# A change to a kernel

A Trainium2 kernel in Tile for eight cores. Each change is traced through the code before it is run; then its result is given, and at the end why.

## The inputs

From the reference program:

~~~python
kernel_name = 'mk_adaln_d1_jaxref_r4_37875c'
~~~

The reference program's inputs, by name, type and shape, before any split over the cores:

~~~text
L0_attn_x: bfloat16 [8, 1024, 256]
L0_attn_norm_w: bfloat16 [256]
L0_attn_in_proj_w: bfloat16 [1024, 256]
L0_attn_conv_w: bfloat16 [512, 4]
L0_attn_conv_b: bfloat16 [512]
L0_attn_x_proj_w: bfloat16 [48, 512]
L0_attn_dt_proj_w: bfloat16 [512, 16]
L0_attn_dt_proj_b: bfloat16 [512]
L0_attn_A_log: bfloat16 [512, 16]
L0_attn_D: bfloat16 [512]
L0_attn_out_proj_w: bfloat16 [256, 512]
L0_ffn_gate_w: bfloat16 [16, 256]
L0_ffn_ws_in: bfloat16 [256, 256]
L0_ffn_vs_in: bfloat16 [256, 256]
L0_ffn_ws_out: bfloat16 [256, 256]
L0_ffn_e_win: bfloat16 [16, 256, 128]
L0_ffn_e_vin: bfloat16 [16, 256, 128]
L0_ffn_e_wout: bfloat16 [16, 128, 256]
L0_c: bfloat16 [8, 256]
L0_wmod: bfloat16 [256, 1536]
~~~

## The kernel

This version passes the check below. Lines that stand in the diff are not repeated here, as marked.

~~~python
# ... lines 1 to 4 stand in the diff
F32R = mybir.dt.float32r
AL = mybir.AluOpType
# ... lines 7 to 16 stand in the diff
def kernel(tc, ins, outs):
    nc = tc.nc
# ... lines 19 to 51 stand in the diff
        G.dma_start(out=vecs[:, 0:2], in_=I["attn_norm_w"].rearrange("(k p) -> p k", p=128))
        G.dma_start(out=vecs[:, 2:6], in_=I["attn_conv_b"].rearrange("(k p) -> p k", p=128))
        G.dma_start(out=vecs[:, 6:10], in_=I["attn_dt_proj_b"].rearrange("(k p) -> p k", p=128))
        G.dma_start(out=vecs[:, 10:14], in_=I["attn_D"].rearrange("(k p) -> p k", p=128))
        xpw = C([48, 512], BF, "xpw")
        SY.dma_start(out=xpw[:], in_=I["attn_x_proj_w"])
        dpw = C([128, 4, 16], BF, "dpw")
# ... lines 59 to 64 stand in the diff
        SY.dma_start(out=gw[:], in_=I["ffn_gate_w"])
# ... lines 66 to 112 stand in the diff
                for k in range(2):
# ... lines 114 to 131 stand in the diff
            g_ = C([128, 256], F32, nm)
            V.tensor_scalar(sg[:], mod[:, m, :], 0.0, 2.0, AL.is_ge, AL.mult)
            V.tensor_scalar(sg[:], sg[:], -1.0, None, AL.add)
            V.tensor_tensor(g_[:], mod[:, m, :], sg[:], AL.mult)
# ... lines 136 to 169 stand in the diff
            P.transpose(pt[:, k * 16:(k + 1) * 16], gw[:, k * 128:(k + 1) * 128], idb[0:16, 0:16])
        V.tensor_copy(gT[:], pt[:, 0:32].rearrange("p (k m) -> p k m", k=2))
        ow = C([128, 4, 256], F32R, "ow")
        for k in range(4):
            pt = mm(BF, 512)
            for i in range(2):
                P.transpose(pt[:, i * 128:(i + 1) * 128], opw[:, i, k * 128:(k + 1) * 128], idb[:])
            V.tensor_tensor(ow[:, k, :], pt[:, 0:256], ga[:], AL.mult)
        Dd = C([128, 4, 128], F16, "Dd")
        for k in range(4):
# ... lines 180 to 398 stand in the diff
~~~

## The check

Each version is built for the chip and then run in the instruction-level simulator with its race detector on. The run must end, and the outputs must be finite and agree with the reference within bounds. A version can fail by a data race, a semaphore race, a deadlock, NaN or inf, wrong values, a read of memory that it has not written, or a refusal by the build. The simulator fills memory that was never written with NaN and refuses most reads of bytes that still belong to an earlier tile. Tile gives a tile its slot at its first write; tiles of one tag take their slots in the order in which the code first writes them, while other ready work may be reordered; a deadlock over slots is found when the kernel is built.

## Change 1, to the kernel above

~~~diff
--- before.py
+++ after.py
@@ -1,4 +1,5 @@
-from concourse import mybir, bass
+from contextlib import ExitStack
+from concourse import bass, mybir
 BF = mybir.dt.bfloat16
 F32 = mybir.dt.float32
 F16 = mybir.dt.float16
@@ -7,10 +8,12 @@
 AF = mybir.ActivationFunctionType
 ET = mybir.EngineType
 T = 1024
-CHUNKS = [512, 512]
-TMAX = max(CHUNKS)
+CHUNKS = [256, 256, 256, 256]
 NT = T // 128
+FT = 256
 EPS = 1e-5
+BIG = 3e38
+SET_EXP = "natural_log_exp_and_others"
 def input_shard_spec():
     ax = ("core_a", "core_b", "hbm")
     return {"L0_attn_x": (ax, None, None), "L0_c": (ax, None)}
@@ -19,33 +22,34 @@
     V, S_, G, P, SY = nc.vector, nc.scalar, nc.gpsimd, nc.tensor, nc.sync
     out = outs[0]
     I = {k[3:]: v[tuple(slice(None) for _ in v.shape)] for k, v in ins.items()}
-    from contextlib import ExitStack
     es = ExitStack()
     with es:
         const = es.enter_context(tc.tile_pool(name="const", bufs=1))
         wk = es.enter_context(tc.tile_pool(name="wk", bufs=2))
         dram = es.enter_context(tc.tile_pool(name="dram", bufs=1, space=bass.MemoryType.DRAM))
-        psb = es.enter_context(tc.psum_pool(name="psb", bufs=3))
+        psb = es.enter_context(tc.psum_pool(name="psb", bufs=2))
         psy = es.enter_context(tc.psum_pool(name="psy", bufs=1))
-        psm = es.enter_context(tc.psum_pool(name="psm", bufs=4))
+        psm = es.enter_context(tc.psum_pool(name="psm", bufs=3))
         pro_es = ExitStack()
         pro = pro_es.enter_context(tc.tile_pool(name="pro", bufs=1))
-        PRO = {"x_sb", "wmod", "win", "wsc", "h", "mod", "ca1", "gas", "gbs", "ga", "gb", "c3", "junk", "opw", "xpw", "dpw", "alog", "gw", "gbb"}
+        PRO = {"x_sb", "wmod", "win", "h", "mod", "ca1", "ga", "gb", "c3", "junk", "opw", "xpw", "dpw", "alog", "gw", "gbb"}
         def C(shape, dt, name):
             return (pro if name in PRO else const).tile(shape, dt, name=name)
-        late = []
-        def W(shape, dt, name, bufs=2):
-            return (late[0] if late else wk).tile(shape, dt, name=name, tag=name, bufs=bufs)
+        def W(shape, dt, name, bufs=2, pool=None):
+            return (pool or wk).tile(shape, dt, name=name, tag=name, bufs=bufs)
         def mm(dt=F32, cols=512):
             return psm.tile([128, cols], dt, name="mm", tag="mm")
+        c_sb = C([128, 2], BF, "c_sb")
+        SY.dma_start(out=c_sb[:], in_=I["c"][0].rearrange("(k p) -> p k", p=128))
         x_sb = C([128, NT, 256], BF, "x_sb")
-        SY.dma_start(out=x_sb[:], in_=I["attn_x"][0].rearrange("(i p) c -> p i c", p=128))
-        c_sb = C([128, 2], BF, "c_sb")
-        G.dma_start(out=c_sb[:], in_=I["c"][0].rearrange("(k p) -> p k", p=128))
+        xr = I["attn_x"][0].rearrange("(i p) c -> p i c", p=128)
+        SY.dma_start(out=x_sb[:, 0:2, :], in_=xr[:, 0:2, :])
         wmod = C([128, 2, 1536], BF, "wmod")
-        S_.dma_start(out=wmod[:], in_=I["wmod"].rearrange("(k p) n -> p k n", p=128))
+        wmr = I["wmod"].rearrange("(k p) n -> p k n", p=128)
+        SY.dma_start(out=wmod[:, :, 0:512], in_=wmr[:, :, 0:512])
         win = C([128, 8, 256], BF, "win")
-        SY.dma_start(out=win[:], in_=I["attn_in_proj_w"].rearrange("(i p) c -> p i c", p=128))
+        wir = I["attn_in_proj_w"].rearrange("(i p) c -> p i c", p=128)
+        SY.dma_start(out=win[:, 0:4, :], in_=wir[:, 0:4, :])
         cw = C([128, 4, 4], BF, "cw")
         SY.dma_start(out=cw[:], in_=I["attn_conv_w"].rearrange("(i p) k -> p i k", p=128))
         vecs = C([128, 14], BF, "vecs")
@@ -59,6 +63,9 @@
         SY.dma_start(out=dpw[:], in_=I["attn_dt_proj_w"].rearrange("(i p) r -> p i r", p=128))
         alog = C([128, 4, 16], BF, "alog")
         SY.dma_start(out=alog[:], in_=I["attn_A_log"].rearrange("(i p) r -> p i r", p=128))
+        SY.dma_start(out=x_sb[:, 2:8, :], in_=xr[:, 2:8, :])
+        SY.dma_start(out=win[:, 4:8, :], in_=wir[:, 4:8, :])
+        SY.dma_start(out=wmod[:, :, 512:1536], in_=wmr[:, :, 512:1536])
         opw = C([128, 2, 512], BF, "opw")
         SY.dma_start(out=opw[:], in_=I["attn_out_proj_w"].rearrange("(i p) d -> p i d", p=128))
         gw = C([16, 256], BF, "gw")
@@ -66,47 +73,38 @@
         fin = C([128, 18, 2, 128], BF, "fin")
         fvi = C([128, 18, 2, 128], BF, "fvi")
         fout = C([128, 18, 256], BF, "fout")
-        for k in range(2):
-            SY.dma_start(out=fin[:, 0:16, k, :], in_=I["ffn_e_win"][:, k * 128:(k + 1) * 128, :].rearrange("e p h -> p e h"))
-            SY.dma_start(out=fvi[:, 0:16, k, :], in_=I["ffn_e_vin"][:, k * 128:(k + 1) * 128, :].rearrange("e p h -> p e h"))
-            SY.dma_start(out=fin[:, 16:18, k, :], in_=I["ffn_ws_in"][k * 128:(k + 1) * 128, :].rearrange("p (e h) -> p e h", e=2))
-            SY.dma_start(out=fvi[:, 16:18, k, :], in_=I["ffn_vs_in"][k * 128:(k + 1) * 128, :].rearrange("p (e h) -> p e h", e=2))
         SY.dma_start(out=fout[:, 0:16, :], in_=I["ffn_e_wout"].rearrange("e h d -> h e d"))
         SY.dma_start(out=fout[:, 16:18, :], in_=I["ffn_ws_out"].rearrange("(e h) d -> h e d", e=2))
+        for k in range(2):
+            ks = slice(k * 128, (k + 1) * 128)
+            SY.dma_start(out=fin[:, 0:16, k, :], in_=I["ffn_e_win"][:, ks, :].rearrange("e p h -> p e h"))
+            SY.dma_start(out=fin[:, 16:18, k, :], in_=I["ffn_ws_in"][ks, :].rearrange("p (e h) -> p e h", e=2))
+            SY.dma_start(out=fvi[:, 0:16, k, :], in_=I["ffn_e_vin"][:, ks, :].rearrange("e p h -> p e h"))
+            SY.dma_start(out=fvi[:, 16:18, k, :], in_=I["ffn_vs_in"][ks, :].rearrange("p (e h) -> p e h", e=2))
         id32 = C([128, 128], F32, "id32")
         G.memset(id32[:], 0.0)
         G.affine_select(out=id32[:], in_=id32[:], compare_op=AL.not_equal, fill=1.0, base=0,
                         pattern=[[-1, 128]], channel_multiplier=1)
-        idr = C([128, 128], F32R, "idr")
-        V.tensor_copy(idr[:], id32[:])
         id16 = C([128, 128], F16, "id16")
         V.tensor_copy(id16[:], id32[:])
         idb = C([128, 128], BF, "idb")
         V.tensor_copy(idb[:], id32[:])
-        idx16 = C([128, 128, 16], F16, "idx16")
-        V.tensor_copy(idx16[:], id32[:].unsqueeze(2).to_broadcast([128, 128, 16]))
-        vec = C([128, 14], F32, "vec")
-        V.tensor_copy(vec[:], vecs[:])
         epst = C([128, 1], F32, "epst")
         V.memset(epst[:], EPS)
-        eng = tc.manual_schedule(engines={ET.Activation})
-        es.enter_context(eng)
+        act_es = ExitStack()
+        act_es.enter_context(tc.manual_schedule(engines={ET.Activation}))
         csil = C([128, 2], F32, "csil")
         S_.activation(csil[:], c_sb[:], AF.Silu)
-        A = C([128, 4, 16], F32, "A")
-        S_.activation(A[:], alog[:], AF.Exp)
-        V.tensor_scalar(A[:], A[:], -1.0, None, AL.mult)
         c3 = C([128, 2, 3, 128], BF, "c3")
-        ctmp = C([128, 2], F32, "ctmp")
-        rem = csil
+        ctmp = C([128, 2, 2], F32, "ctmp")
+        rem = csil[:]
         for j in range(3):
-            for k in range(2):
-                V.tensor_copy(c3[:, k, j, :], rem[:, k:k + 1].to_broadcast([128, 128]))
+            V.tensor_copy(c3[:, :, j, :], rem.unsqueeze(2).to_broadcast([128, 2, 128]))
             if j < 2:
-                V.tensor_tensor(ctmp[:] if j == 0 else ctmp[:], rem[:], c3[:, :, j, 0], AL.subtract)
-                rem = ctmp
+                V.tensor_tensor(ctmp[:, j, :], rem, c3[:, :, j, 0], AL.subtract)
+                rem = ctmp[:, j, :]
         mod = C([128, 6, 256], F32, "mod")
-        for n in range(3):
+        def mod_rows(n):
             pm = mm()
             i = 0
             for j in range(3):
@@ -114,18 +112,219 @@
                     P.matmul(pm[:], c3[:, k, j, :], wmod[:, k, n * 512:(n + 1) * 512], start=(i == 0), stop=(i == 5))
                     i += 1
             V.tensor_copy(mod[:, 2 * n:2 * n + 2, :], pm[:].rearrange("p (a b) -> p a b", a=2))
+        def rstd(dst, src, scale):
+            S_.activation(dst, src, AF.Ln, bias=epst[:, 0:1], scale=scale)
+            S_.activation(dst, dst, AF.Exp, scale=-0.5)
+        st = C([128, NT, 6], F32, "st")
+        mv = C([128, NT, 2], F32, "mv")
+        rs = C([128, NT], F32, "rs")
+        ss = C([128, NT], F32, "ss")
+        rr = C([128, NT], F32, "rr")
+        h = C([128, NT, 256], F32, "h")
+        junk = C([128, 256], BF, "junk")
+        ca1 = C([128, 256], F32, "ca1")
+        def ln1_stats(lo, hi):
+            for i in range(lo, hi):
+                V.bn_stats(st[:, i, :], x_sb[:, i, :])
+                V.bn_aggr(mv[:, i, :], st[:, i, :])
+            rstd(rs[:, lo:hi], mv[:, lo:hi, 1], 1.0)
+        def ln1_h(lo, hi, eng):
+            for i in range(lo, hi):
+                V.tensor_scalar(h[:, i, :], x_sb[:, i, :], mv[:, i, 0:1], rs[:, i:i + 1], AL.subtract, AL.mult)
+                eng.tensor_tensor(h[:, i, :], h[:, i, :], ca1[:], AL.mult)
+                eng.tensor_tensor(h[:, i, :], h[:, i, :], mod[:, 0, :], AL.add)
+        def ln1_rr(lo, hi):
+            for i in range(lo, hi):
+                S_.activation(junk[:], h[:, i, :], AF.Square, accum_out=ss[:, i:i + 1])
+            rstd(rr[:, lo:hi], ss[:, lo:hi], 1.0 / 256)
+        S_.preload_act_table_set(SET_EXP)
+        mod_rows(0)
+        ln1_stats(0, 2)
+        V.tensor_scalar(ca1[:], mod[:, 1, :], 1.0, None, AL.add)
+        ln1_h(0, 2, V)
+        ln1_rr(0, 2)
+        vec = C([128, 14], F32, "vec")
+        V.tensor_copy(vec[:], vecs[:])
+        cwf = C([128, 4, 4], F32, "cwf")
+        V.tensor_copy(cwf[:], cw[:])
+        wxi = C([128, 2, 4, 512], F16, "wxi")
+        wz = C([128, 2, 512], BF, "wz")
+        ev = 0
+        for k in range(4):
+            wsc = pro.tile([128, 4, 256], F16, name="wsc", tag="wsc", bufs=2)
+            for et in range(4):
+                V.tensor_scalar(wsc[:, et, :], win[:, et, :], cwf[:, et, k:k + 1], None, AL.mult)
+            for ck in range(2):
+                pt = mm(F16, 512)
+                for et in range(4):
+                    P.transpose(pt[:, et * 128:(et + 1) * 128], wsc[:, et, ck * 128:(ck + 1) * 128], id16[:])
+                (V.tensor_copy if ck else S_.copy)(wxi[:, ck, k, :], pt[:])
+        hT = C([128, 2, 3 + T], F16, "hT")
+        V.memset(hT[:, :, 0:3], 0.0)
+        def hT_tile(i):
+            hr = W([128, 256], F32, "hr")
+            V.tensor_scalar(hr[:], h[:, i, :], rr[:, i:i + 1], None, AL.mult)
+            pt = mm()
+            for ck in range(2):
+                P.transpose(pt[:, ck * 128:(ck + 1) * 128], hr[:, ck * 128:(ck + 1) * 128], id32[:])
+            S_.activation(hT[:, 0, 3 + i * 128:3 + (i + 1) * 128], pt[:, 0:128], AF.Copy, scale=vec[:, 0:1])
+            V.tensor_scalar(hT[:, 1, 3 + i * 128:3 + (i + 1) * 128], pt[:, 128:256], vec[:, 1:2], None, AL.mult)
+        A = C([128, 4, 16], F32, "A")
+        S_.activation(A[:], alog[:], AF.Exp)
+        V.tensor_scalar(A[:], A[:], -1.0, None, AL.mult)
+        idx16 = C([128, 128, 16], F16, "idx16")
+        V.tensor_copy(idx16[:], id16[:].unsqueeze(2).to_broadcast([128, 128, 16]))
+        xpT = C([128, 4, 48], BF, "xpT")
+        pt = mm(BF, 512)
+        for k in range(4):
+            P.transpose(pt[:, k * 128:k * 128 + 48], xpw[:, k * 128:(k + 1) * 128], idb[0:48, 0:48])
+        V.tensor_copy(xpT[:], pt[:].rearrange("p (k m) -> p k m", k=4)[:, :, 0:48])
+        dpT = C([16, 512], BF, "dpT")
+        pt = mm(BF, 512)
+        for k in range(4):
+            P.transpose(pt[0:16, k * 128:(k + 1) * 128], dpw[:, k, :], idb[:])
+        V.tensor_copy(dpT[:], pt[0:16, :])
+        for ck in range(2):
+            pt = mm(BF, 512)
+            for et in range(4):
+                P.transpose(pt[:, et * 128:(et + 1) * 128], win[:, 4 + et, ck * 128:(ck + 1) * 128], idb[:])
+            V.tensor_copy(wz[:, ck, :], pt[:])
+        carry = C([128, 4, 16], F32, "carry")
+        cdram = dram.tile([16, T], F16, name="cdram")
+        wdram = dram.tile([16, T], BF, name="wdram")
+        every = [dram.tile([8, FT, 256], BF, name="every%d" % j) for j in range(T // FT)]
+        class Ch:
+            pass
+        def pre(ci):
+            d = chs[ci]
+            t0, tcn = d.t0, d.tcn
+            n = tcn // 128
+            def CT(shape, dt, name):
+                return W(shape, dt, name, 2)
+            d.u = CT([128, 4, tcn], F16, "u")
+            d.sz = CT([128, 4, tcn], F16, "sz")
+            d.dg = CT([128, n, 128, 16], F16, "dg")
+            d.dl = CT([128, 4, tcn], F32, "dl")
+            d.duT = CT([128, n, 512], F16, "duT")
+            if ci == 0:
+                for i in range(n):
+                    hT_tile(i)
+            per = 512 // tcn
+            def conv_bank(ms):
+                pu = mm()
+                first = True
+                for j, m in enumerate(ms):
+                    for k in range(4):
+                        for ck in range(2):
+                            P.matmul(pu[:, j * tcn:(j + 1) * tcn], wxi[:, ck, k, m * 128:(m + 1) * 128], hT[:, ck, t0 + k:t0 + k + tcn],
+                                     start=first, stop=(m == ms[-1] and k == 3 and ck == 1))
+                            first = False
+                def act():
+                    for j, m in enumerate(ms):
+                        S_.activation(d.u[:, m, :], pu[:, j * tcn:(j + 1) * tcn], AF.Silu, bias=vec[:, 2 + m:3 + m])
+                return act
+            def z_bank(ms):
+                pz = mm()
+                first = True
+                for j, m in enumerate(ms):
+                    for ck in range(2):
+                        P.matmul(pz[:, j * tcn:(j + 1) * tcn], wz[:, ck, m * 128:(m + 1) * 128], hT[:, ck, 3 + t0:3 + t0 + tcn],
+                                 start=first, stop=(m == ms[-1] and ck == 1))
+                        first = False
+                def act():
+                    S_.activation(d.sz[:, ms[0]:ms[-1] + 1, :], pz[:].rearrange("p (m t) -> p m t", t=tcn), AF.Silu)
+                return act
+            groups = [list(range(m, m + per)) for m in range(0, 4, per)]
+            jobs = [(conv_bank, g) for g in groups] + [(z_bank, g) for g in groups]
+            acts = []
+            for ji, (f, g) in enumerate(jobs):
+                acts.append(f(g))
+                yield
+                if len(acts) == 3 or ji == len(jobs) - 1:
+                    for a in acts:
+                        a()
+                    acts = []
+                    if ji < len(jobs) - 1 and ci > 0:
+                        S_.preload_act_table_set(SET_EXP)
+                    yield
+            S_.preload_act_table_set(SET_EXP)
+            px = mm()
+            for k in range(4):
+                P.matmul(px[0:48, 0:tcn], xpT[:, k, :], d.u[:, k, :], start=(k == 0), stop=(k == 3))
+            dtT = W([16, FT], F16, "dtT", 1)
+            S_.copy(dtT[:, 0:tcn], px[0:16, 0:tcn])
+            Ct = W([48, FT], F16, "Ct", 1)
+            S_.copy(Ct[32:48, 0:tcn], px[32:48, 0:tcn])
+            SY.dma_start(out=cdram[:, t0:t0 + tcn], in_=Ct[32:48, 0:tcn])
+            yield
+            pb = mm()
+            for i in range(n):
+                for k in range(4):
+                    P.matmul(pb[:, i * 16:(i + 1) * 16], d.u[:, k, i * 128:(i + 1) * 128], xpT[:, k, 16:32], start=(i == 0 and k == 0), stop=(i == n - 1 and k == 3))
+            Bt = W([128, 4, 16], F16, "Bt")
+            V.tensor_copy(Bt[:, 0:n, :], pb[:, 0:n * 16].rearrange("p (i s) -> p i s", s=16))
+            yield
+            df = W([128, 4], F32, "df")
+            for mp in range(0, 4, 2):
+                pds = []
+                for m in (mp, mp + 1):
+                    pd = mm()
+                    P.matmul(pd[:, 0:tcn], dpT[:, m * 128:(m + 1) * 128], dtT[:, 0:tcn], start=True, stop=True)
+                    e_ = W([128, FT], F32, "e_")
+                    S_.activation(e_[:, 0:tcn], pd[:, 0:tcn], AF.Exp, bias=vec[:, 6 + m:7 + m])
+                    pds.append((m, pd, e_))
+                yield
+                for m, pd, e_ in pds:
+                    V.tensor_scalar(e_[:, 0:tcn], e_[:, 0:tcn], 1e13, None, AL.min)
+                    S_.activation(e_[:, 0:tcn], e_[:, 0:tcn], AF.Ln, bias=1.0)
+                yield
+                for m, pd, e_ in pds:
+                    V.scalar_tensor_tensor(d.dl[:, m, :], pd[:, 0:tcn], vec[:, 6 + m:7 + m], e_[:, 0:tcn], AL.add, AL.max)
+                    du = W([128, FT], F16, "du")
+                    V.tensor_tensor(du[:, 0:tcn], d.dl[:, m, :], d.u[:, m, :], AL.mult)
+                    if ci > 0:
+                        V.tensor_copy(df[:, m:m + 1], d.dl[:, m, 0:1])
+                    V.memset(d.dl[:, m, 0:1], BIG)
+                    pt = mm(F16, 512)
+                    for i in range(n):
+                        P.transpose(pt[:, i * 128:(i + 1) * 128], du[:, i * 128:(i + 1) * 128], id16[:])
+                    S_.copy(d.duT[:, :, m * 128:(m + 1) * 128], pt[:, 0:tcn].rearrange("p (i c) -> p i c", c=128))
+                    if m >= n:
+                        yield
+                    if m < n:
+                        V.tensor_tensor(d.dg[:, m, :, :], idx16[:], Bt[:, m, :].unsqueeze(1).to_broadcast([128, 128, 16]), AL.mult)
+                        yield
+            if ci > 0:
+                d.aC = W([128, 4, 16], F32, "aC")
+                V.tensor_tensor(d.aC[:], A[:], df[:].unsqueeze(2).to_broadcast([128, 4, 16]), AL.mult)
+                S_.activation(d.aC[:], d.aC[:], AF.Exp)
+            yield
+        chs = []
+        t0 = 0
+        for ci, tcn in enumerate(CHUNKS):
+            d = Ch()
+            d.t0, d.tcn, d.ci = t0, tcn, ci
+            chs.append(d)
+            t0 += tcn
+        for _ in pre(0):
+            pass
+        ln1_stats(2, NT)
+        ln1_h(2, NT, G)
+        ln1_rr(2, NT)
+        for i in range(2, NT):
+            hT_tile(i)
+        mod_rows(1)
+        mod_rows(2)
         pc = mm()
         for q in range(4):
             i = 0
             for j in range(3):
                 for k in range(2):
-                    P.matmul(pc[:, q:q + 1], wmod[:, k, 768 + q * 128:768 + (q + 1) * 128], c3[:, k, j, 0:1], start=(i == 0), stop=(i == 5))
+                    P.matmul(pc[:, q:q + 1], wmod[:, k, 768 + q * 128:768 + (q + 1) * 128], c3[:, k, j, 0:1], start=(q == 0 and i == 0), stop=(q == 3 and i == 5))
                     i += 1
         mcol = C([128, 4], F32, "mcol")
         V.tensor_copy(mcol[:], pc[:, 0:4])
         V.tensor_scalar(mcol[:, 2:4], mcol[:, 2:4], 1.0, None, AL.add)
-        ca1 = C([128, 256], F32, "ca1")
-        V.tensor_scalar(ca1[:], mod[:, 1, :], 1.0, None, AL.add)
         gat = []
         for nm, m in (("ga", 2), ("gb", 5)):
             sg = pro.tile([128, 256], F32, name="gsg", tag="gsg", bufs=1)
@@ -136,34 +335,13 @@
             V.scalar_tensor_tensor(g_[:], g_[:], 0.25, sg[:], AL.max, AL.mult)
             gat.append(g_)
         ga, gb = gat
-        cwf = C([128, 4, 4], F32, "cwf")
-        V.tensor_copy(cwf[:], cw[:])
-        wxi = C([128, 2, 4, 512], F16, "wxi")
-        wz = C([128, 2, 512], BF, "wz")
-        for k in range(4):
-            wsc = pro.tile([128, 4, 256], F16, name="wsc", tag="wsc", bufs=2)
-            for et in range(4):
-                V.tensor_scalar(wsc[:, et, :], win[:, et, :], cwf[:, et, k:k + 1], None, AL.mult)
-            for ck in range(2):
-                pt = mm(F16, 512)
-                for et in range(4):
-                    P.transpose(pt[:, et * 128:(et + 1) * 128], wsc[:, et, ck * 128:(ck + 1) * 128], id16[:])
-                (V.tensor_copy if k % 2 else S_.copy)(wxi[:, ck, k, :], pt[:])
-        for ck in range(2):
-            pt = mm(BF, 512)
-            for et in range(4):
-                P.transpose(pt[:, et * 128:(et + 1) * 128], win[:, 4 + et, ck * 128:(ck + 1) * 128], idb[:])
-            V.tensor_copy(wz[:, ck, :], pt[:])
-        xpT = C([128, 4, 48], BF, "xpT")
-        pt = mm(BF, 512)
-        for k in range(4):
-            P.transpose(pt[:, k * 128:k * 128 + 48], xpw[:, k * 128:(k + 1) * 128], idb[0:48, 0:48])
-        V.tensor_copy(xpT[:], pt[:].rearrange("p (k m) -> p k m", k=4)[:, :, 0:48])
-        dpT = C([16, 512], BF, "dpT")
-        pt = mm(BF, 512)
-        for k in range(4):
-            P.transpose(pt[0:16, k * 128:(k + 1) * 128], dpw[:, k, :], idb[:])
-        V.tensor_copy(dpT[:], pt[0:16, :])
+        res = C([128, NT, 256], F16, "res")
+        for i in range(NT):
+            rtmp = pro.tile([128, 256], F32, name="rtmp", tag="rtmp", bufs=2)
+            G.tensor_tensor(rtmp[:], h[:, i, :], ga[:], AL.mult)
+            G.tensor_tensor(res[:, i, :], rtmp[:], x_sb[:, i, :], AL.add)
+        idr = C([128, 128], F32R, "idr")
+        V.tensor_copy(idr[:], id32[:])
         gT = C([128, 2, 16], BF, "gT")
         pt = mm(BF, 512)
         for k in range(2):
@@ -180,219 +358,235 @@
             V.tensor_scalar(Dd[:, k, :], id16[:], vec[:, 10 + k:11 + k], None, AL.mult)
         gbb = C([128, 256], BF, "gbb")
         V.tensor_copy(gbb[:], gb[:])
-        for e in range(18):
-            G.tensor_tensor(fout[:, e, :], fout[:, e, :], gbb[:], AL.mult)
-        def rstd(dst, src, scale):
-            S_.activation(dst, src, AF.Ln, bias=epst[:, 0:1], scale=scale)
-            S_.activation(dst, dst, AF.Exp, scale=-0.5)
-        st = C([128, NT, 6], F32, "st")
-        mv = C([128, NT, 2], F32, "mv")
-        rs = C([128, NT], F32, "rs")
-        for i in range(NT):
-            V.bn_stats(st[:, i, :], x_sb[:, i, :])
-            V.bn_aggr(mv[:, i, :], st[:, i, :])
-        rstd(rs[:], mv[:, :, 1], 1.0)
-        h = C([128, NT, 256], F32, "h")
-        ss = C([128, NT], F32, "ss")
-        junk = C([128, 256], BF, "junk")
-        for i in range(NT):
-            V.tensor_scalar(h[:, i, :], x_sb[:, i, :], mv[:, i, 0:1], rs[:, i:i + 1], AL.subtract, AL.mult)
-            V.tensor_tensor(h[:, i, :], h[:, i, :], ca1[:], AL.mult)
-            V.tensor_tensor(h[:, i, :], h[:, i, :], mod[:, 0, :], AL.add)
-            S_.activation(junk[:], h[:, i, :], AF.Square, accum_out=ss[:, i:i + 1])
-        rr = C([128, NT], F32, "rr")
-        rstd(rr[:], ss[:], 1.0 / 256)
-        res = C([128, NT, 256], F16, "res")
-        for i in range(NT):
-            G.tensor_tensor(res[:, i, :], h[:, i, :], ga[:], AL.mult)
-            G.tensor_tensor(res[:, i, :], res[:, i, :], x_sb[:, i, :], AL.add)
-        hT = C([128, 2, 3 + T], F16, "hT")
-        V.memset(hT[:, :, 0:3], 0.0)
-        for i in range(NT):
-            hr = W([128, 256], F32, "hr")
-            V.tensor_scalar(hr[:], h[:, i, :], rr[:, i:i + 1], None, AL.mult)
-            pt = mm()
-            for ck in range(2):
-                P.transpose(pt[:, ck * 128:(ck + 1) * 128], hr[:, ck * 128:(ck + 1) * 128], id32[:])
-            for ck in range(2):
-                S_.activation(hT[:, ck, 3 + i * 128:3 + (i + 1) * 128], pt[:, ck * 128:(ck + 1) * 128], AF.Copy, scale=vec[:, ck:ck + 1])
-        carry = C([128, 4, 16], F32, "carry")
-        cdram = dram.tile([16, T], F16, name="cdram")
-        wdram = dram.tile([16, T], BF, name="wdram")
-        def pre(t0, tcn):
-            d = {}
-            n = tcn // 128
-            u = W([128, 4, TMAX], F16, "u")
-            sz = W([128, 4, TMAX], F16, "sz", 2)
+        for e in range(0, 18, 6):
+            V.tensor_tensor(fout[:, e:e + 6, :], fout[:, e:e + 6, :], gbb[:].unsqueeze(1).to_broadcast([128, 6, 256]), AL.mult)
+        act_es.close()
+        pro_es.close()
+        L = es.enter_context(tc.tile_pool(name="late", bufs=1, reuse_waits="tile"))
+        def LW(shape, dt, name, bufs=2):
+            return W(shape, dt, name, bufs, L)
+        es.enter_context(tc.manual_schedule(engines={ET.Activation, ET.DVE, ET.PE, ET.Pool}))
+        steps = []
+        for d in chs:
+            gsz = 1024 // d.tcn
+            d.k0 = len(steps)
             for m in range(4):
-                pu = mm()
-                i = 0
-                for k in range(4):
-                    for ck in range(2):
-                        P.matmul(pu[:, 0:tcn], wxi[:, ck, k, m * 128:(m + 1) * 128], hT[:, ck, t0 + k:t0 + k + tcn], start=(i == 0), stop=(i == 7))
-                        i += 1
-                S_.activation(u[:, m, 0:tcn], pu[:, 0:tcn], AF.Silu, bias=vec[:, 2 + m:3 + m])
-            for m in range(4):
-                pz = mm()
-                for ck in range(2):
-                    P.matmul(pz[:, 0:tcn], wz[:, ck, m * 128:(m + 1) * 128], hT[:, ck, 3 + t0:3 + t0 + tcn], start=(ck == 0), stop=(ck == 1))
-                S_.activation(sz[:, m, 0:tcn], pz[:, 0:tcn], AF.Silu)
-            px = mm()
-            for k in range(4):
-                P.matmul(px[0:48, 0:tcn], xpT[:, k, :], u[:, k, 0:tcn], start=(k == 0), stop=(k == 3))
-            dtT = W([16, TMAX], F16, "dtT")
-            V.tensor_copy(dtT[:, 0:tcn], px[0:16, 0:tcn])
-            Ct = W([48, TMAX], F16, "Ct", 1)
-            V.tensor_copy(Ct[32:48, 0:tcn], px[32:48, 0:tcn])
-            SY.dma_start(out=cdram[:, t0:t0 + tcn], in_=Ct[32:48, 0:tcn])
-            Cb = W([128, 16, TMAX], F16, "Cb", 1)
-            for g in range(4):
-                SY.dma_start(out=Cb[:, 4 * g:4 * g + 4, 0:tcn], in_=cdram[4 * g:4 * g + 4, t0:t0 + tcn].unsqueeze(0).to_broadcast([128, 4, tcn]))
-            dg = W([128, TMAX // 128, 128, 16], F16, "dg", 1)
-            for i in range(n):
-                pb = mm()
-                for k in range(4):
-                    P.matmul(pb[:, 0:16], u[:, k, i * 128:(i + 1) * 128], xpT[:, k, 16:32], start=(k == 0), stop=(k == 3))
-                Bt = W([128, 16], F16, "Bt")
-                V.tensor_copy(Bt[:], pb[:, 0:16])
-                V.tensor_tensor(dg[:, i, :, :], idx16[:], Bt[:].unsqueeze(1).to_broadcast([128, 128, 16]), AL.mult)
-            dl = W([128, 4, TMAX], F32, "dl", 1)
-            duT = W([128, TMAX // 128, 512], F16, "duT")
-            for m in range(4):
-                pd = mm()
-                P.matmul(pd[:, 0:tcn], dpT[:, m * 128:(m + 1) * 128], dtT[:, 0:tcn], start=True, stop=True)
-                e_ = W([128, TMAX], F32, "e_")
-                S_.activation(e_[:, 0:tcn], pd[:, 0:tcn], AF.Exp, bias=vec[:, 6 + m:7 + m])
-                V.tensor_scalar(e_[:, 0:tcn], e_[:, 0:tcn], 1e13, None, AL.min)
-                S_.activation(e_[:, 0:tcn], e_[:, 0:tcn], AF.Ln, bias=1.0)
-                V.scalar_tensor_tensor(dl[:, m, 0:tcn], pd[:, 0:tcn], vec[:, 6 + m:7 + m], e_[:, 0:tcn], AL.add, AL.max)
-                du = W([128, TMAX], F16, "du")
-                V.tensor_tensor(du[:, 0:tcn], dl[:, m, 0:tcn], u[:, m, 0:tcn], AL.mult)
-                pt = mm(F16, 512)
-                for i in range(n):
-                    P.transpose(pt[:, i * 128:(i + 1) * 128], du[:, i * 128:(i + 1) * 128], id16[:])
-                V.tensor_copy(duT[:, 0:n, m * 128:(m + 1) * 128], pt[:].rearrange("p (i c) -> p i c", c=128)[:, 0:n, :])
-            yg = W([128, 4, TMAX], F32R, "yg", 1)
-            return dict(u=u, sz=sz, Cb=Cb, dg=dg, dl=dl, duT=duT, yg=yg, t0=t0, tcn=tcn, n=n)
-        def scan_block(d, m, last):
-            t0, tcn, n = d["t0"], d["tcn"], d["n"]
-            py = psy.tile([128, 512], F32, name="py", tag="py")
-            P.matmul(py[:, 0:tcn], Dd[:, m, :], d["u"][:, m, 0:tcn], start=True, stop=False)
-            for s in range(16):
-                dA = W([128, TMAX], F32, "dA", 5)
-                S_.activation(dA[:, 0:tcn], d["dl"][:, m, 0:tcn], AF.Exp, scale=A[:, m, s:s + 1])
-                pb = psb.tile([128, 512], F32, name="pb", tag="pb")
-                for i in range(n):
-                    P.matmul(pb[:, i * 128:(i + 1) * 128], d["duT"][:, i, m * 128:(m + 1) * 128], d["dg"][:, i, :, s], start=True, stop=True)
-                st_ = W([128, TMAX], F32, "Sst", 4)
-                init = 0.0 if t0 == 0 else carry[:, m, s:s + 1]
-                V.tensor_tensor_scan(st_[:, 0:tcn], dA[:, 0:tcn], pb[:, 0:tcn], init, AL.mult, AL.add)
-                if not last:
-                    V.tensor_copy(carry[:, m, s:s + 1], st_[:, tcn - 1:tcn])
-                sc = W([128, TMAX], F32R, "sc", 3)
-                G.tensor_tensor(sc[:, 0:tcn], st_[:, 0:tcn], d["Cb"][:, s, 0:tcn], AL.mult)
-                P.matmul(py[:, 0:tcn], idr[:], sc[:, 0:tcn], start=False, stop=(s == 15))
-            V.tensor_tensor(d["yg"][:, m, 0:tcn], py[:, 0:tcn], d["sz"][:, m, 0:tcn], AL.mult)
-        FT = 256
-        def LW(shape, dt, name, bufs=2):
-            return L.tile(shape, dt, name=name, tag=name, bufs=bufs)
-        def mid(d, o):
-            t0, n = d["t0"] + o, FT // 128
-            x1 = LW([128, n, 256], F32, "x1", 2)
+                for g in range(16 // gsz):
+                    steps.append((d, m, g * gsz, gsz, g == 0, g == 16 // gsz - 1))
+            d.k1 = len(steps)
+        K = len(steps)
+        cst, dAt, pbt, sct = {}, {}, {}, {}
+        def load_c(k):
+            if k >= K:
+                return
+            d, m, s0, gs, fi, la = steps[k]
+            t = W([128, gs, d.tcn], F16, "cst", 4)
+            SY.dma_start(out=t[:], in_=cdram[s0:s0 + gs, d.t0:d.t0 + d.tcn].unsqueeze(0).to_broadcast([128, gs, d.tcn]))
+            cst[k] = t
+        def exps(k):
+            if k >= K:
+                return
+            d, m, s0, gs, fi, la = steps[k]
+            t = W([128, gs, d.tcn], F32, "dA", 3)
+            for j in range(gs):
+                S_.activation(t[:, j, :], d.dl[:, m, :], AF.Exp, scale=A[:, m, s0 + j:s0 + j + 1])
+            dAt[k] = t
+        def bmm(k):
+            if k >= K:
+                return
+            d, m, s0, gs, fi, la = steps[k]
+            n = d.tcn // 128
+            if fi and d.ci > 0:
+                V.tensor_tensor(d.aC[:, m, :], d.aC[:, m, :], carry[:, m, :], AL.mult)
+            t = psb.tile([128, gs, d.tcn], F32, name="pb", tag="pb")
+            perb = 512 // d.tcn
+            for b in range(2):
+                js = range(b * perb, (b + 1) * perb)
+                first = True
+                for j in js:
+                    for i in range(n):
+                        lastmm = (j == js[-1] and i == n - 1 and d.ci == 0)
+                        P.matmul(t[:, j, i * 128:(i + 1) * 128], d.duT[:, i, m * 128:(m + 1) * 128], d.dg[:, i, :, s0 + j], start=first, stop=lastmm)
+                        first = False
+                if d.ci > 0:
+                    P.matmul(t[:, js[0]:js[-1] + 1, 0], id32[:], d.aC[:, m, s0 + js[0]:s0 + js[-1] + 1], start=False, stop=True)
+            pbt[k] = t
+        def scan(k):
+            d, m, s0, gs, fi, la = steps[k]
+            t = W([128, gs, d.tcn], F32, "Sst", 2)
+            fl = lambda a: a[:].rearrange("p s t -> p (s t)")
+            V.tensor_tensor_scan(fl(t), fl(dAt.pop(k)), fl(pbt.pop(k)), 0.0, AL.mult, AL.add)
+            if d.ci < len(chs) - 1:
+                V.tensor_copy(carry[:, m, s0:s0 + gs], t[:, :, d.tcn - 1])
+            s = W([128, gs, d.tcn], F32R, "sc", 3)
+            G.tensor_tensor(s[:], t[:], cst.pop(k)[:], AL.mult)
+            sct[k] = s
+        def ysum(k):
+            if k < 0 or k >= K:
+                return
+            d, m, s0, gs, fi, la = steps[k]
+            if fi:
+                d.py = psy.tile([128, 512], F32, name="py", tag="py")
+                P.matmul(d.py[:, 0:d.tcn], Dd[:, m, :], d.u[:, m, :], start=True, stop=False)
+            s = sct.pop(k)
+            for j in range(gs):
+                P.matmul(d.py[:, 0:d.tcn], idr[:], s[:, j, :], start=False, stop=(la and j == gs - 1))
+        def ygate(k):
+            if k < 0 or k >= K:
+                return
+            d, m, s0, gs, fi, la = steps[k]
+            if la:
+                if m == 0:
+                    d.yg = W([128, 4, FT], F32R, "yg", 2)
+                V.tensor_tensor(d.yg[:, m, 0:d.tcn], d.py[:, 0:d.tcn], d.sz[:, m, :], AL.mult)
+        class Fx:
+            pass
+        def mid(f):
+            d, o = f.d, f.o
+            t0, n = d.t0 + o, FT // 128
+            f.t0, f.n = t0, n
+            f.x1 = LW([128, n, 256], F32, "x1", 2)
+            f.h2T = LW([128, 2, FT], F16, "h2T")
             mv2 = LW([128, n, 2], F32, "mv2")
-            h2T = LW([128, 2, FT], F16, "h2T")
             for i in range(n):
                 po = mm()
                 c0 = o + i * 128
                 for k in range(4):
-                    P.matmul(po[:, 0:256], d["yg"][:, k, c0:c0 + 128], ow[:, k, :], start=(k == 0), stop=(k == 3))
-                V.tensor_tensor(x1[:, i, :], po[:, 0:256], res[:, t0 // 128 + i, :], AL.add)
+                    P.matmul(po[:, 0:256], d.yg[:, k, c0:c0 + 128], ow[:, k, :], start=(k == 0), stop=False)
+                P.matmul(po[:, 0:256], id16[:], res[:, t0 // 128 + i, :], start=False, stop=True)
+                S_.copy(f.x1[:, i, :], po[:, 0:256])
+            yield
+            for i in range(n):
                 st2 = LW([128, 6], F32, "st2")
-                V.bn_stats(st2[:], x1[:, i, :])
+                V.bn_stats(st2[:], f.x1[:, i, :])
                 V.bn_aggr(mv2[:, i, :], st2[:])
             rs2 = LW([128, n], F32, "rs2")
             rstd(rs2[:], mv2[:, :, 1], 1.0)
-            cT = LW([16, FT], BF, "cT", 1)
+            yield
             for i in range(n):
                 xn = LW([128, 256], F32, "xn2")
-                V.tensor_scalar(xn[:], x1[:, i, :], mv2[:, i, 0:1], rs2[:, i:i + 1], AL.subtract, AL.mult)
+                V.tensor_scalar(xn[:], f.x1[:, i, :], mv2[:, i, 0:1], rs2[:, i:i + 1], AL.subtract, AL.mult)
                 pt = mm()
                 for ck in range(2):
                     P.transpose(pt[:, ck * 128:(ck + 1) * 128], xn[:, ck * 128:(ck + 1) * 128], id32[:])
                 for ck in range(2):
-                    V.tensor_scalar(h2T[:, ck, i * 128:(i + 1) * 128], pt[:, ck * 128:(ck + 1) * 128], mcol[:, 2 + ck:3 + ck], mcol[:, ck:ck + 1], AL.mult, AL.add)
-                pg = mm()
+                    S_.activation(f.h2T[:, ck, i * 128:(i + 1) * 128], pt[:, ck * 128:(ck + 1) * 128], AF.Identity, scale=mcol[:, 2 + ck:3 + ck], bias=mcol[:, ck:ck + 1])
+            yield
+            pg = mm()
+            for i in range(n):
                 for ck in range(2):
-                    P.matmul(pg[:, 0:16], h2T[:, ck, i * 128:(i + 1) * 128], gT[:, ck, :], start=(ck == 0), stop=(ck == 1))
-                lg = LW([128, 16], F32, "lg")
-                V.tensor_scalar(lg[:], pg[:, 0:16], 16.65, None, AL.min)
-                m8 = LW([128, 8], F32, "m8")
-                V.max(m8[:], lg[:])
-                V.memset(m8[:, 4:8], 1e9)
-                rp = LW([128, 16], F32, "rp")
-                V.match_replace(rp[:], m8[:], lg[:], 1e30)
-                sgm = LW([128, 16], F32, "sgm")
-                S_.activation(sgm[:], lg[:], AF.Exp, scale=-1.0)
-                V.tensor_scalar(sgm[:], sgm[:], 1.0, None, AL.add)
-                V.reciprocal(sgm[:], sgm[:])
-                sm = LW([128, 1], F32, "sm")
-                V.scalar_tensor_tensor(sgm[:], rp[:], 1e29, sgm[:], AL.is_ge, AL.mult, accum_out=sm[:])
-                V.reciprocal(sm[:], sm[:])
-                V.tensor_scalar(sgm[:], sgm[:], sm[:, 0:1], None, AL.mult)
-                pt2 = mm()
-                P.transpose(pt2[0:16, 0:128], sgm[:], id32[:])
-                V.tensor_copy(cT[:, i * 128:(i + 1) * 128], pt2[0:16, 0:128])
+                    P.matmul(pg[:, i * 16:(i + 1) * 16], f.h2T[:, ck, i * 128:(i + 1) * 128], gT[:, ck, :], start=(i == 0 and ck == 0), stop=(i == n - 1 and ck == 1))
+            lg = LW([128, n, 16], F32, "lg")
+            V.tensor_scalar(lg[:], pg[:, 0:n * 16].rearrange("p (i e) -> p i e", e=16), 16.65, None, AL.min)
+            rp = LW([128, n, 16], F32, "rp")
+            m8 = LW([128, n, 8], F32, "m8")
+            for i in range(n):
+                V.max(m8[:, i, :], lg[:, i, :])
+            V.memset(m8[:, :, 4:8], 1e9)
+            for i in range(n):
+                V.match_replace(rp[:, i, :], m8[:, i, :], lg[:, i, :], 1e30)
+            sgm = LW([128, n, 16], F32, "sgm")
+            S_.activation(sgm[:], lg[:], AF.Exp, scale=-1.0)
+            yield
+            V.tensor_scalar(sgm[:], sgm[:], 1.0, None, AL.add)
+            V.reciprocal(sgm[:], sgm[:])
+            V.scalar_tensor_tensor(sgm[:], rp[:], 1e29, sgm[:], AL.is_ge, AL.mult)
+            sm = LW([128, n], F32, "sm")
+            V.reduce_sum(sm[:], sgm[:], axis=mybir.AxisListType.X)
+            V.reciprocal(sm[:], sm[:])
+            V.tensor_tensor(sgm[:], sgm[:], sm[:].unsqueeze(2).to_broadcast([128, n, 16]), AL.mult)
+            pt2 = mm()
+            for i in range(n):
+                P.transpose(pt2[0:16, i * 128:(i + 1) * 128], sgm[:, i, :], id32[:])
+            cT = LW([16, FT], BF, "cT", 1)
+            S_.copy(cT[:], pt2[0:16, 0:FT])
             SY.dma_start(out=wdram[:, t0:t0 + FT], in_=cT[:])
-            cb = LW([128, 16, FT], BF, "cb", 1)
-            SY.dma_start(out=cb[:], in_=wdram[:, t0:t0 + FT].unsqueeze(0).to_broadcast([128, 16, FT]))
-            hv = LW([128, 18, FT], BF, "hv", 1)
-            return dict(x1=x1, h2T=h2T, cb=cb, hv=hv, t0=t0, n=n)
-        def ffn_units(f, lo, hi):
-            for e in range(lo, hi):
+            f.cb = LW([128, 16, FT], BF, "cb", 1)
+            SY.dma_start(out=f.cb[:], in_=wdram[:, t0:t0 + FT].unsqueeze(0).to_broadcast([128, 16, FT]))
+            f.hv = LW([128, 18, FT], BF, "hv", 1)
+            f.sl = {}
+            yield
+        def burst(f, us):
+            phs = []
+            for u in us:
                 ph = mm()
+                for j in range(2):
+                    e = 2 * u + j
+                    for ck in range(2):
+                        P.matmul(ph[:, j * FT:(j + 1) * FT], fin[:, e, ck, :], f.h2T[:, ck, :], start=(j == 0 and ck == 0), stop=(j == 1 and ck == 1))
+                phs.append(ph)
+            for u, ph in zip(us, phs):
+                sl = LW([128, 2, FT], BF, "sl", 5)
+                S_.activation(sl[:], ph[:].rearrange("p (j t) -> p j t", j=2), AF.Silu)
+                f.sl[u] = sl
+            S_.preload_act_table_set(SET_EXP)
+        def comb(f, u):
+            if u < 8:
+                G.tensor_tensor(f.sl[u][:], f.sl[u][:], f.cb[:, 2 * u:2 * u + 2, :], AL.mult)
+        def prod(f, u):
+            pv = mm()
+            for j in range(2):
+                e = 2 * u + j
                 for ck in range(2):
-                    P.matmul(ph[:, 0:FT], fin[:, e, ck, :], f["h2T"][:, ck, :], start=(ck == 0), stop=(ck == 1))
-                sl = LW([128, FT], BF, "sl", 3)
-                S_.activation(sl[:], ph[:, 0:FT], AF.Silu)
-                pv = mm()
-                for ck in range(2):
-                    P.matmul(pv[:, 0:FT], fvi[:, e, ck, :], f["h2T"][:, ck, :], start=(ck == 0), stop=(ck == 1))
-                V.tensor_tensor(f["hv"][:, e, :], sl[:], pv[:, 0:FT], AL.mult)
-                if e < 16:
-                    V.tensor_tensor(f["hv"][:, e, :], f["hv"][:, e, :], f["cb"][:, e, :], AL.mult)
-        def ffn_out(f):
-            t0, n = f["t0"], f["n"]
-            mine = LW([128, n, 256], BF, "mine", 2)
-            for i in range(n):
-                po = mm()
-                for e in range(18):
-                    P.matmul(po[:, 0:256], f["hv"][:, e, i * 128:(i + 1) * 128], fout[:, e, :], start=(e == 0), stop=(e == 17))
-                V.tensor_tensor(mine[:, i, :], po[:, 0:256], f["x1"][:, i, :], AL.add)
-            every = LW([128, 8, n, 256], BF, "every", 1)
-            with tc.collective(replica_groups=[list(range(8))], shared_outs=[every[:]], sems=1) as cc:
+                    P.matmul(pv[:, j * FT:(j + 1) * FT], fvi[:, e, ck, :], f.h2T[:, ck, :], start=(j == 0 and ck == 0), stop=(j == 1 and ck == 1))
+            V.tensor_tensor(f.hv[:, 2 * u:2 * u + 2, :], f.sl.pop(u)[:], pv[:].rearrange("p (j t) -> p j t", j=2), AL.mult)
+        def fout_tile(f, i):
+            if i == 0:
+                f.mine = LW([128, f.n, 256], BF, "mine", 2)
+            po = mm()
+            for e in range(18):
+                P.matmul(po[:, 0:256], f.hv[:, e, i * 128:(i + 1) * 128], fout[:, e, :], start=(e == 0), stop=(e == 17))
+            V.tensor_tensor(f.mine[:, i, :], po[:, 0:256], f.x1[:, i, :], AL.add)
+        def send(f):
+            ev_ = every[f.t0 // FT]
+            with tc.collective(replica_groups=[list(range(8))], shared_outs=[ev_[:]], sems=1) as cc:
                 (recv,) = cc.sems
-                inc = cc.remote_dma_broadcast_einops(every[:], mine[:], remote_sem=recv, repeat="R p i c -> S p R i c")
-                cc.wait_inc(recv, inc, acquire=[every[:]])
-            for r in range(8):
-                SY.dma_start(out=out[r, t0:t0 + FT, :].rearrange("(i p) c -> p i c", p=128), in_=every[:, r, :, :])
-        pro_es.close()
-        L = es.enter_context(tc.tile_pool(name="late", bufs=1, reuse_waits="tile"))
-        d0 = pre(0, CHUNKS[0])
-        for m in range(4):
-            scan_block(d0, m, False)
-        d1 = pre(CHUNKS[0], CHUNKS[1])
-        f0 = mid(d0, 0)
-        for m in range(4):
-            if m < 2:
-                ffn_units(f0, m * 9, m * 9 + 9)
-            else:
-                ffn_units(f1, (m - 2) * 9, (m - 2) * 9 + 9)
-            scan_block(d1, m, True)
-            if m == 1:
-                ffn_out(f0)
-                f1 = mid(d0, 256)
-        ffn_out(f1)
-        for o in (0, 256):
-            f = mid(d1, o)
-            ffn_units(f, 0, 18)
-            ffn_out(f)
+                inc = cc.remote_dma_broadcast_einops(ev_[:].rearrange("r (i p) c -> r i p c", p=128), f.mine[:], remote_sem=recv, repeat="R p i c -> S R i p c")
+                cc.wait_inc(recv, inc, acquire=[ev_[:]])
+            SY.dma_start(out=out[:, f.t0:f.t0 + FT, :], in_=ev_[:])
+        def ffn(f):
+            yield from mid(f)
+            for b in range(3):
+                us = [3 * b, 3 * b + 1, 3 * b + 2]
+                burst(f, us)
+                for u in us:
+                    comb(f, u)
+                yield
+                for u in us:
+                    prod(f, u)
+                    yield
+            for i in range(f.n):
+                fout_tile(f, i)
+                yield
+            send(f)
+        fs = []
+        for d in chs:
+            f = Fx()
+            f.d, f.o = d, 0
+            fs.append(f)
+        fill = [(0, 2, pre(1)), (chs[1].k0, 2, pre(2)), (chs[1].k0 + 6, 3, ffn(fs[0])),
+                (chs[2].k0, 2, pre(3)), (chs[2].k0 + 6, 3, ffn(fs[1])),
+                (chs[3].k0 + 3, 2, ffn(fs[2])), (K + 3, 2, ffn(fs[3]))]
+        def filler(k):
+            if fill and k >= fill[0][0]:
+                n = fill[0][1]
+                for _ in range(n):
+                    if fill and next(fill[0][2], "end") == "end":
+                        fill.pop(0)
+                        return
+        for k in range(3):
+            load_c(k)
+        exps(0)
+        exps(1)
+        bmm(0)
+        k = 0
+        while k < K + 4 or fill:
+            ygate(k - 3)
+            load_c(k + 3)
+            exps(k + 2)
+            bmm(k + 1)
+            if k < K:
+                scan(k)
+            ysum(k - 2)
+            filler(k)
+            k += 1
~~~

### Trace

**Step 1. Hunks in order.**
- Imports and constants: `CHUNKS` becomes four chunks of 256; `FT`, `BIG` and `SET_EXP` are added.
- Pools: `psb` bufs 2, `psm` bufs 3, `psy` 1. `wsc` and `rtmp` come straight from `pro`. Loads of `x_sb`, `win`, `wmod` are split.
- Prologue: statistics are split into tiles 0–1 and 2–7; `pre` becomes a generator; `every` becomes four DRAM tiles.
- `pc`, `res`, `fout`: one start flag per bank for `pc`; `rtmp` stages `res`; `fout` is scaled six experts at a time.
- Main loop: grouped scan steps with `cst`, `dA`, `pb`, `Sst`, `sc`; carry injected by matmul; `ffn` generators; `send` through DRAM; a `fill` schedule.

**Step 2. Prologue names and moved reads.** `mod_rows(0)` reads `wmod[:, :, 0:512]`, the part loaded first, and writes mod rows 0 and 1, which `ca1` and `ln1_h` read. `wsc` reads `win` et 0–3; `wz` reads 4–7, loaded by the second DMA. `pre(0)` convolves columns 0 to 258 of `hT`: the memset covers 0–2, and `hT_tile(0)` and `(1)` cover 3–258. `vec` is copied before `hT_tile` runs, and `rr[:, 0:2]` is set by `ln1_rr(0, 2)`. Tiles 2–7 come before `pre(1)`. For `ctmp`, j=0 writes `ctmp[:, 0, :]` from `csil` and j=1 writes `ctmp[:, 1, :]` from it. Every name has its writer.

**Step 3. Are `pro` tiles read after `pro_es.close()`?** `pre(1)` to `pre(3)` read `wxi`, `wz`, `hT`, `xpT`, `dpT`, `idx16`, `A`, `vec`, none in `PRO`. `ffn` reads `ow`, `gT`, `mcol`, `fin`, `fvi`, `fout`, `res`, all const. `ga`, `gb`, `gbb`, `h`, `x_sb` have their last reads before the close. No late reader remains.

**Step 4. PSUM space and SBUF space.** A `pb` tile is [128, 4, 256] fp32, 4 KiB, two banks; two slots take 4 banks, `psy` 1, `psm` 3: eight in all. SBUF per partition: const near 59 KiB, wk near 91 KiB (dg 16, dA 12, sc 12, and so on), pro near 45 KiB, about 195 KiB together against the roughly 208 KiB usable. Late needs about 33 KiB in place of pro. There is room.

**Step 5. One start flag for several column groups.** In `conv_bank`, only the first matmul of j=0 has `start=True`; columns 256–511 start with it false. The Trainium skill's PSUM page says `first_mm` clears the bits of the whole 2 KiB bank in the quadrants written, and a later matmul overwrites where the bit is clear. So j=1's first matmul overwrites and the next seven add. `z_bank`, `pc`, `pb` in `pre`, `pg`, `burst` and `prod` have the same form with disjoint columns and all 128 partitions. In `bmm` the flag is reset per b, and each b is one bank (perb = 2). The sums are right.

**Step 6. Scan reset.** `fl` joins four states of 256 columns into one scan of 1024. Does state leak across j? `V.memset(d.dl[:, m, 0:1], BIG)` makes column 0 of each segment exp(3e38·A) with `A` = −exp(alog) negative. The product is hugely negative or −inf, and the ScalarE page gives −Inf→0 for exp. State times 0 is 0. `du` is computed from `dl` before the memset, and `df` saves the old value for ci > 0. No inf is stored.

**Step 7. Carry.** For ci > 0, `aC` = exp(A·df), then at the first step of m it is multiplied by `carry[:, m, :]`, and `P.matmul(t[:, js[0]:js[-1] + 1, 0], id32[:], ...)` adds it where the F16 matmuls already set the bits. This gives dA0·carry + the input term. Step 16 (ci=1, m=0) has its `bmm` at k=15; carry m=0 came from scans 0–3. Step 28 (m=3), at k=27, uses scans 12–15. The overwrite by `scan(16)` follows `bmm(16)`. Both matmul operands are fp32 in SBUF. Values agree with the recurrence.

**Step 8. Does `pre` finish in time?** Yields for n=2: jobs 6, Ct 1, Bt 1, first pair 4, second pair 4, end 1: 17, so 18 calls. `pre(1)` at two a trip runs k=0 to 8; `load_c(16)` comes at k=13. `pre(2)` runs k=16–24, needed at k=29. `ffn(fs[0])` has 5 + 12 + 2 yields, 20 calls at three a trip: k=25–31. `pre(3)` runs k=32–40, needed at k=45. `ffn(fs[1])` takes 41–47, `ffn(fs[2])` 51–60, the last from 67. Their `yg` is complete after `ygate(15)`, `(31)`, `(47)`, `(63)` at k=18, 34, 50, 66. Each precedes its reader.

**Step 9. Slot cycles in the fixed order.** `dA` (3): `exps(k+2)` needs `scan(k-1)`. `cst` (4): load k+3 needs Pool k−1. `sc` (3): Pool k needs `ysum(k-3)`, one trip earlier. `Sst` (2) needs Pool k−2. `pb` (2): `bmm(k+1)` needs `scan(k-1)`. `py` (1): `ygate(k-3)` opens the trip and `ysum(k-2)` follows. All point backward.

The exception is `sz` (2). Call 4 of `pre(2)`, at k=17, writes chunk 2's `sz` into chunk 0's slot, whose last reader `ygate(15)` is written at k=18. Could ACT and DVE wait on each other? ACT stalls at that Silu. DVE reaches `ygate(15)` after `scan(17)`, whose `dA` came from ACT at k=15 and `pb` from PE at k=16; `ysum(15)` is before the filler at k=17. Nothing there needs ACT after the stall, so DVE proceeds and frees the slot. `pre(3)` repeats this at k=33 and 34. A stall, not a cycle.

**Step 10. `mm` with three slots.** `conv_bank` twice and `z_bank` hold three, then the acts drain them in order; job 4 waits for the first act. In the delta part, two `pd` plus one `pt` make three; m+1's `pt` takes the slot of the first `pd`, already read. `burst` holds three `ph` and drains them at once. Only one generator is live at a time, and the step code uses no `mm`.

**Step 11. Operands.** Pool touches only SBUF: `h`, `rtmp`, `res`, `sc`, `sl`·`cb`. `po` adds `id16` by `res`, both F16, into an F32R group; `py` has an F16 first matmul too, and PSUM accumulates in fp32. `Ct` copies partitions 32–47 to 32–47. `st2`, `lg`, `m8`, `rp` are written before use. `sl` (5) has at most three live. The normalising sum by `reduce_sum` equals the former accumulator output.

**Step 12. Exchange.** The target view is `r i p c`, and the pattern `S R i p c` puts own `mine` [p, i, c] at row R. Four separate `every` tiles are never reused, and `cc.wait_inc(recv, inc, acquire=[ev_[:]])` precedes the copy to `out`. Every core sends before its `cc.wait_inc`. Whether the builder takes a DRAM target here is not shown; the Trainium skill mentions remote DMA into HBM as a thing that occurs.

**Step 13. Weighing.** No certain fault was met. The riskiest new access is chunk 2's `sz` write ahead of the old tile's last read, closed by `ygate(k - 3)` depending on nothing after it. Next come the DRAM collective and the BIG reset, closed by the memset after `du`. The forecast is a pass, with residual risk in a slot deadlock or a builder refusal.

Verdict before the run: it passes the check (chance of passing: 77 in 100).

### Result

The version produced NaN or inf.

~~~text
concourse.bass_interp.WorkerFailure: Worker process crashed during simulation: 1 (exit code 1), 2 (exit code 1), 3 (exit code 1), 4 (exit code 1), 5 (exit code 1), 6 (exit code 1), 7 (exit code 1), 8 (exit code 1)
Worker 1 raised bass_rust.NonfiniteError: dt.float32@dl_329_set:[[1024, 128], [1, 256]]_scaled_and_biased has 128 nonfinite elements, 0.390625%
(The other workers' errors are in this exception's `raised`, and on stderr.)
~~~

## Trying a fix

Worker 1's message names `dl_329_set`, the fp32 tile `d.dl`, one block `[128] x [256]`, after scale and bias: 128 nonfinite elements, 0.390625%, which is one in 256, or one per partition. That fits column 0. `V.memset(d.dl[:, m, 0:1], BIG)` puts 3e38 there, and `exps` passes it to `S_.activation(..., AF.Exp, scale=A[:, m, s0 + j:s0 + j + 1])`. `A` is -exp(alog), so once its magnitude passes about 1.13 the product exceeds the fp32 maximum of about 3.4e38 and becomes -inf before Exp. The check refuses this intermediate although Exp would give 0. The change set it off with `BIG = 3e38`. A repair that keeps the sentinel needs a value whose product stays finite and still underflows Exp. The constant is the one place feeding all four chunks, and keeps the grouped scan.

~~~diff
--- before.py
+++ after.py
@@ -13,5 +13,5 @@
 FT = 256
 EPS = 1e-5
-BIG = 3e38
+BIG = 1e20
 SET_EXP = "natural_log_exp_and_others"
 def input_shard_spec():
~~~

With 1e20 the scaled value stays finite for any magnitude of `A` below about 3.4e18, and Exp still gives 0 for any above about 1e-18, so every segment starts from a zero multiplier. No tile, order or slot changes. The remaining risk is a second fault that the early stop hid: the strided carry matmul, the exchange through DRAM or the late fill order. The build has already accepted them, so a pass is likely. Chance of passing: 85 in 100.

The patched version passed the check.

The run confirms that a finite scaled input cures the refusal on the inputs drawn; the patched version was not run on a chip. The grouped scan stays, but the reset loses range: with an |`A`| well below 1e-18 it no longer suppresses the state, and nothing printed bounds `alog`. "The constant is the one place feeding all four chunks" is false: the `V.memset` line in `pre` and the lines that set `A` serve all four too.

## Why change 1 failed

The deciding rule comes from the message: the simulator rejects a nonfinite value after scale and bias, before the function is applied. Before the change, `dl` held no sentinel and each state's scan took its own `init`, so no such product arose. The ScalarE page gives exp's -Inf→0 as measured, after the affine, so the reset works with -inf too. On a chip nothing is harmed by this; only the checker objects. The patch therefore only quiets the check: for any |`A`| that made the product infinite and stays below about 3.4e18, Exp gives 0 with either constant.

The trace in hindsight. Step 6 went wrong. It reached the place and wrote "The product is hugely negative or −inf", then closed with "No inf is stored". That tested only what lands in `dA`, assuming an infinity inside the activation is not examined. The check as stated asks for finite outputs, and it also names NaN or inf, without limiting them to the outputs, among the ways a version fails. The trace never divided 3.403e38 by 3e38: the quotient, about 1.134, is exceeded by |`A`| = exp(`alog`) for any `alog` above about 0.126, and nothing printed bounds `alog`.

Step 13 listed the BIG reset among the risks but closed it by "the memset after `du`", which orders the accesses and says nothing of the range. It should have ranked first.

The call counts in step 8 recount correctly: 17 yields and 18 calls for `pre`, 19 yields and 20 calls for `ffn`. The other two risks that step 13 named, the slot order around `sz` and the exchange through DRAM, did not stop the patched version, which passed with both unchanged.

To carry over. When a change plants a huge sentinel that an ACTIVATE will scale, multiply it by the largest scale the inputs allow and compare with the fp32 limit before the function is applied. A finite exp result does not clear the simulator's check of the scaled input.
